# A change to a kernel

A Trainium2 kernel in raw Bass. Each change is traced through the code before it is run; then its result is given, and at the end why.

## The inputs

The reference program's inputs, by name, type and shape:

~~~text
dense_ctx: float32 [512, 16]
ids: int32 [512, 40]
tbl_0: float32 [1000, 64]
tbl_1: float32 [1000, 64]
tbl_2: float32 [1250, 64]
tbl_3: float32 [1000, 64]
tbl_4: float32 [1000, 64]
tbl_5: float32 [125000, 64]
tbl_6: float32 [12500, 64]
tbl_7: float32 [1000, 64]
tbl_8: float32 [12500, 64]
tbl_9: float32 [125000, 64]
tbl_10: float32 [125000, 64]
tbl_11: float32 [12500, 64]
tbl_12: float32 [1000, 64]
tbl_13: float32 [1000, 64]
tbl_14: float32 [1250, 64]
tbl_15: float32 [1250, 64]
tbl_16: float32 [12500, 64]
tbl_17: float32 [1000, 64]
tbl_18: float32 [12500, 64]
tbl_19: float32 [12500, 64]
tbl_20: float32 [1250, 64]
tbl_21: float32 [1000, 64]
tbl_22: float32 [1000, 64]
tbl_23: float32 [1000, 64]
tbl_24: float32 [12500, 64]
tbl_25: float32 [1250, 64]
tbl_26: float32 [1000, 64]
tbl_27: float32 [1250, 64]
tbl_28: float32 [1000, 64]
tbl_29: float32 [1000, 64]
tbl_30: float32 [1000, 64]
tbl_31: float32 [1000, 64]
tbl_32: float32 [1000, 64]
tbl_33: float32 [1000, 64]
tbl_34: float32 [1250, 64]
tbl_35: float32 [1250, 64]
tbl_36: float32 [1000, 64]
tbl_37: float32 [1000, 64]
tbl_38: float32 [12500, 64]
tbl_39: float32 [1000, 64]
W_top1: float32 [796, 512]
b_top1: float32 [512]
W_top2: float32 [512, 256]
b_top2: float32 [256]
W_top3: float32 [256, 1]
L0_rec_W: float32 [780, 64, 64]
~~~

## The kernel

This version passes the check below.

~~~python
from contextlib import ExitStack
import numpy as np
import concourse.bass as bass
from concourse import mybir
ALU = mybir.AluOpType
ACT = mybir.ActivationFunctionType
F32 = mybir.dt.float32
I32 = mybir.dt.int32
P = 128
B = 512
BT = B // P
F = 40
D = 64
NP = F // 2
N_DENSE = 16
N1, N2 = 512, 256
M1, M2 = N1 // P, N2 // P
ONE_HOT_PAIRS = (0, 2, 4, 6)
ONE_HOT_FIELDS = (0, 1, 3, 4, 7, 12, 13, 17)
TABLE_ROWS = 1000
TK = 8
KEPT = ((1, 3, 5, 7), (8, 9, 10, 11))
KEPT_PAIRS = KEPT[0] + KEPT[1]
BY_ACT, BY_POOL, BY_DVE = range(3)
STREAMS = (BY_ACT, BY_POOL, BY_DVE)
ROW_PAIRS = (tuple(range(8, NP)), tuple(range(16, NP)), (14, 15))
KEPT_OF = (0, 1, 1)
ROW_PROD_SLOTS = (4, 2, 1)
ROW_W_SLOTS = 2
ROW_SUMS = 16
ROW_EVERY = (2.15, 1.62)
POOL_EVERY, DVE_EVERY = 2.1, 4
CHUNK = 8
W_SLOTS = 4
Y_SLOTS = 3
G_UNITS = 8
ROW_SLOTS = 4
ROUND = 4
ROW_LAG = 2
BANK_ROUNDS = 8
SUM_LAG = 3
MIX_SLOTS = 2
LEAD = 5
COMES = (0, 2, 1, 4, 3, 6, 5) + tuple(range(7, NP))
EARLY_JOBS = {0: [("look", 0), ("look", 2), ("turn", 1)], 2: [("look", 4)], 5: [("turn", 3)], 9: [("look", 6)],
              15: [("turn", 5)]}
EARLY_PAIRS = 7
LOOK_IN_SUMS = 4
WARM_UP = 17
TK_STEP = 2
TK_STEPS = TK // TK_STEP
ROWS_AT = {0: [(n, i) for n in range(2) for i in range(TK_STEPS)] + [(2, 0), (2, 1), (2, 2)], 1: [(2, 3)],
           3: [(3, 0)], 5: [(3, 1)], 6: [(3, 2)], 8: [(3, 3)]}
PARTIAL_EVERY = 4
SPACER = 128
EVEN_PAIRS, EVEN_UNITS = (9, 10, 11, 12), (16, 52)
CLOSE_GATHERS = 8
def plan_order():
    one_hot, others = list(ONE_HOT_FIELDS), [f for f in range(F) if f not in ONE_HOT_FIELDS]
    return [(one_hot if p // 2 in ONE_HOT_PAIRS else others).pop(0) for p in range(F)]
ORDER = plan_order()
GATHERED = [k for k in range(NP) if k not in ONE_HOT_PAIRS]
def plan_units():
    units = []
    for n, k in enumerate(COMES):
        by_rows = [m for t in STREAMS if k in ROW_PAIRS[t] for m in KEPT[KEPT_OF[t]]]
        own = [("cross", min(m, k), max(m, k)) for m in sorted(COMES[:n]) if m not in by_rows]
        if k == 6:
            own.insert(2, ("inner", 0))
        elif k > 3 and k % 4 == 3:
            own.insert(6, ("inner", k // 4))
        units += own
    start = [units.index(("cross", 0, ROW_PAIRS[t][0])) for t in STREAMS]
    before_pool = start[BY_POOL] - start[BY_ACT]
    behind = [[] for _ in units]
    for t in STREAMS:
        for i in range(BT * len(ROW_PAIRS[t])):
            k, bt = ROW_PAIRS[t][i // BT], i % BT
            if t == BY_ACT:
                at, least = ROW_EVERY[0] * i, 2 * bt
                if at > before_pool:
                    at = before_pool + ROW_EVERY[1] * (i - before_pool / ROW_EVERY[0])
            elif t == BY_POOL:
                at, least = 2 + POOL_EVERY * i, bt + 1
            else:
                at, least = -start[t] % ROUND + DVE_EVERY * i, 0
            behind[max(start[t] + int(at), units.index(("cross", 0, k)) + least)].append(("rows", k, bt, t))
    units = [u for unit, more in zip(units, behind) for u in [unit] + more]
    return units, {k: units.index(("cross", 0, k)) for k in range(1, NP)}
UNITS, FIRST = plan_units()
STEPS = len(UNITS)
SUMMED = [s for s, u in enumerate(UNITS) if u[0] != "rows"]
ROWED = [[s for s, u in enumerate(UNITS) if u[0] == "rows" and u[3] == t] for t in STREAMS]
NUMBER = {s: n for units in (SUMMED, *ROWED) for n, s in enumerate(units)}
CHUNKS = -(-len(SUMMED) // CHUNK)
ROUNDS = -(-len(SUMMED) // ROUND)
SUM_BANKS, ROW_BANKS = (0, 1, 3, 5), (2, 4, 6)
BANKS = 7
PARTIAL_PAIRS = 2
EARLY_BANKS = 2 * PARTIAL_PAIRS
ROW_UNITS = [(k, t) for t in STREAMS for k in ROW_PAIRS[t]]
LAST_OF_GROUP = {(k, t): ROWED[t][BT * ROW_PAIRS[t].index(k) + BT - 1] for k, t in ROW_UNITS}
ROW_GROUPS = sorted(ROW_UNITS, key=LAST_OF_GROUP.get)
Z_TURN_LAG = (16, 10)
BANK_GROUPS = (P // ROW_SUMS, len(ROW_UNITS) - P // ROW_SUMS - 2, 2)
GROUPS_TO = [sum(BANK_GROUPS[:n + 1]) for n in range(3)]
ROW_COLUMNS = ROW_SUMS * len(ROW_GROUPS)
LAST_ROWS = ROW_SUMS * BANK_GROUPS[-1]
DENSE_ROW = 32
Z_TURNS_AT = [LAST_OF_GROUP[ROW_GROUPS[to - 1]] + lag for to, lag in zip(GROUPS_TO, Z_TURN_LAG)] + [STEPS]
assert STEPS == 195 and BANK_ROUNDS * 3 < ROUNDS <= BANK_ROUNDS * 4 and LAST_ROWS == DENSE_ROW and max(BANK_GROUPS) * ROW_SUMS <= P
INNER_AT = {u[1]: s for s, u in enumerate(UNITS) if u[0] == "inner"}
def pairs_of(s):
    unit = UNITS[s]
    if unit[0] == "cross":
        _, m, k = unit
        return [(h, h, hh, 2 * m + h, 2 * k + hh) for h in range(2) for hh in range(2)]
    a = 4 * unit[1]
    return [(n % 2, n // 2, n % 2 ^ n // 2, 2 * (a + n) + n % 2, 2 * (a + n) + 1 - n % 2) for n in range(4)]
def w_columns(s, bank, half):
    at = bank if UNITS[s][0] == "inner" else half
    return slice(D * at, D * at + D)
def bank_of_round(r):
    return SUM_BANKS[r // BANK_ROUNDS]
def z_row(s, bank, half):
    r, u = divmod(NUMBER[s], ROUND)
    return bank_of_round(r), 32 * u + 4 * (r % BANK_ROUNDS) + 2 * bank + half
def row_pairs(k, t):
    return [(h, 2 * n + hh, 2 * k + h, 2 * m + hh)
            for h in range(2) for n, m in enumerate(KEPT[KEPT_OF[t]]) for hh in range(2)]
def row_sum(k, t, h, n):
    return ROW_SUMS * ROW_GROUPS.index((k, t)) + ROW_SUMS // 2 * h + n
def rows_before(n, t):
    return BT * sum(group[1] == t for group in ROW_GROUPS[:GROUPS_TO[n]])
def row_bank(n):
    return slice(ROW_SUMS * (GROUPS_TO[n] - BANK_GROUPS[n]), ROW_SUMS * GROUPS_TO[n])
def plan_jobs():
    jobs_at = [[] for _ in range(STEPS + 1)]
    for at, jobs in EARLY_JOBS.items():
        jobs_at[at] += jobs
    for k in range(EARLY_PAIRS, NP):
        jobs_at[FIRST[k] - LEAD].append(("turn", k))
    for q, s in INNER_AT.items():
        jobs_at[max(FIRST[4 * q + 3], s - 6)].append(("mix", q))
    for pair in range(PARTIAL_PAIRS):
        at = SUMMED[ROUND * BANK_ROUNDS * (2 + pair) - 1] + SUM_LAG + 3
        if pair == 1:
            at = max(at, Z_TURNS_AT[0] + 4)
        for m in range(M1):
            while any(job[0] == "turn" for jobs in jobs_at[at - PARTIAL_EVERY + 1:at + PARTIAL_EVERY] for job in jobs):
                at += 1
            jobs_at[at].append(("partial", pair, m))
            at += PARTIAL_EVERY
    for n, at in enumerate(Z_TURNS_AT):
        jobs_at[at].append(("z_turn", n))
    return jobs_at
JOBS_AT = plan_jobs()
JOBS = [job for at in JOBS_AT for job in at]
TURNS = [job for job in JOBS if job[0] != "mix"]
TURN_SEQ = {job: n for n, job in enumerate(TURNS)}
EARLY_TURNS = sum(job[0] != "mix" for job in JOBS_AT[0])
TURN_BANK = [2 * Y_SLOTS - n if n < EARLY_TURNS else 2 * Y_SLOTS for n in range(len(TURNS))]
TURN_BANK[TURN_SEQ["look", LOOK_IN_SUMS]] = SUMS_BANK = 2 * Y_SLOTS + 1
ON_DVE = [job[0] == "partial" and job[1] > 0 for job in TURNS]
LOOKS = [job[1] for job in TURNS if job[0] == "look"]
def plan_row_groups():
    groups = []
    for n, (k, t) in enumerate(ROW_UNITS):
        j = ROW_PAIRS[t].index(k)
        free = FIRST[EARLY_PAIRS - 1 if t == BY_ACT else ROW_PAIRS[t][0] - 2]
        if j >= ROW_W_SLOTS:
            free = ROWED[t][BT * (j - ROW_W_SLOTS + 1) - 1]
        c = max(c for c in range(CHUNKS) if c < W_SLOTS or SUMMED[CHUNK * (c - W_SLOTS + 1) - 1] <= free)
        groups.append((free, n, c))
    return [(n, c) for _, n, c in sorted(groups)]
ROW_GROUP_AT = plan_row_groups()
assert LOOKS == list(ONE_HOT_PAIRS)
def round_at(s):
    last = s - SUM_LAG
    if last >= 0 and UNITS[last][0] != "rows" and NUMBER[last] % ROUND == ROUND - 1:
        return NUMBER[last] // ROUND
    return None
def plan_dve_sums():
    sums_at = {}
    for row in ROWED[BY_DVE]:
        s = next(s for s in range(row, STEPS) if s not in sums_at and round_at(s) is not None)
        sums_at[s] = row
    return sums_at
DVE_SUMS_AT = plan_dve_sums()
def last_of_round(r):
    return SUMMED[min(ROUND * r + ROUND, len(SUMMED)) - 1]
def dlrm_tower(nc, ids, ids_one_hot, row_numbers, small_tables, tables, dense_t, w_units, w_rows, w1, b1, w2, b2, w3, out):
    ctx = ExitStack()
    with ctx:
        def sb(name, shape, dt=F32):
            return ctx.enter_context(nc.sbuf_tensor(name, shape, dt))
        def ps(name, shape):
            return ctx.enter_context(nc.psum_tensor(name, shape, F32))
        def sem(name):
            return ctx.enter_context(nc.semaphore(name))
        ids_sb = sb("ids_sb", [P, BT, F], I32)
        ident = sb("ident", [P, P])
        selector = sb("selector", [P, 62])
        rows = sb("rows", [P, ROW_SLOTS, BT, 2 * D])
        kept = sb("kept", [P, 2, BT, 4, 2 * D])
        x = sb("x", [P, NP, B])
        numbers = sb("numbers", [P, TK])
        w_sb = sb("w_sb", [P, W_SLOTS, CHUNK * P])
        prod = sb("prod", [P, 2 * G_UNITS, B])
        z_sb = sb("z_sb", [P, BANKS, B])
        w3_sb = sb("w3_sb", [P, M2])
        b1_sb = sb("b1_sb", [P, M1])
        b2_sb = sb("b2_sb", [P, M2])
        x_mix = sb("x_mix", [P, MIX_SLOTS, 2, B])
        spacer = sb("spacer", [P, SPACER])
        with nc.sbuf_tensor("one_hot", [P, 2, TK, B], F32) as one_hot, \
                nc.sbuf_tensor("table", [P, len(LOOKS), 2, TK, D], F32) as table:
            pass
        row_prod = [sb(f"row_prod{t}", [P, ROW_PROD_SLOTS[t], 2, B]) for t in STREAMS]
        w_rows_sb = sb("w_rows_sb", [P, len(STREAMS), ROW_W_SLOTS, B])
        z_rows = sb("z_rows", [P, BT, ROW_COLUMNS])
        w1_sb = sb("w1_sb", [P, BANKS, N1])
        w2_sb = sb("w2_sb", [P, M1, N2])
        partial_sb = sb("partial_sb", [P, M1 - 1, B])
        partial = [partial_sb[:, m, :] for m in range(M1 - 1)] + [z_sb[:, 0, :]]
        ids_all = x[:, NP - 2 * len(LOOKS):NP, :].bitcast(I32)
        h1_sb = prod[:, 0:M1, :]
        h2_sb = prod[:, M1:M1 + M2, :]
        y_sb = prod[0:1, M1 + M2, :]
        y_ps = ps("y_ps", [P, Y_SLOTS, 2, B])
        z_ps = ps("z_ps", [P, B])
        t_ps = ps("t_ps", [P, B])[:]
        def turn_ps(n):
            bank = TURN_BANK[n]
            if bank == SUMS_BANK:
                return z_ps[:]
            return t_ps if bank == 2 * Y_SLOTS else y_ps[:, bank // 2, bank % 2, :]
        h1_ps = [y_ps[:, m // 2, m % 2, :] for m in range(M1)]
        h2_ps = [y_ps[:, 2, m, :] for m in range(M2)]
        out_ps = t_ps[0:1, :]
        ids_loaded = sem("ids_loaded")
        gathered = [sem(f"gathered{s}") for s in range(len(KEPT_PAIRS) + ROW_SLOTS)]
        w_rows_loaded = [[sem(f"w_rows_loaded{t}_{s}") for s in range(ROW_W_SLOTS)] for t in STREAMS]
        w_loaded = [sem(f"w_loaded{s}") for s in range(W_SLOTS)]
        table_loaded = [sem(f"table_loaded{n}") for n in range(len(LOOKS))]
        looked_loaded = [sem(f"looked_loaded{n}") for n in range(len(LOOKS))]
        numbers_loaded = sem("numbers_loaded")
        w1_loaded = sem("w1_loaded")
        mlp_loaded = sem("mlp_loaded")
        dense_loaded = sem("dense_loaded")
        ident_zeroed = sem("ident_zeroed")
        ident_ready = sem("ident_ready")
        spaced = sem("spaced")
        selector_zeroed = sem("selector_zeroed")
        selector_ready = sem("selector_ready")
        z_zeroed = sem("z_zeroed")
        one_hot_made = sem("one_hot_made")
        one_hot_used = sem("one_hot_used")
        turned = sem("turned")
        turn_on_act = sem("turn_on_act")
        turn_on_dve = sem("turn_on_dve")
        mixed = sem("mixed")
        y_ready = sem("y_ready")
        prod_ready = sem("prod_ready")
        round_summed = sem("round_summed")
        rows_by_act = sem("rows_by_act")
        rows_halved = sem("rows_halved")
        rows_by_pool = sem("rows_by_pool")
        rows_by_dve = sem("rows_by_dve")
        rows_summed = (rows_by_act, rows_by_pool, rows_by_dve)
        z_saved = sem("z_saved")
        h1_summed = sem("h1_summed")
        h1_added = sem("h1_added")
        h1_ready = sem("h1_ready")
        h2_summed = sem("h2_summed")
        h2_ready = sem("h2_ready")
        out_summed = sem("out_summed")
        out_ready = sem("out_ready")
        out_stored = sem("out_stored")
        def rows_of(n):
            kept_pairs = len(KEPT_PAIRS)
            if n < kept_pairs:
                return n, 1
            return kept_pairs + (n - kept_pairs) % ROW_SLOTS, (n - kept_pairs) // ROW_SLOTS + 1
        def rows_ap(n, bt):
            place, _ = rows_of(n)
            if n < len(KEPT_PAIRS):
                return kept[:, place // 4, bt, place % 4, :]
            return rows[:, place - len(KEPT_PAIRS), bt, :]
        def wait_turn_done(eng, n):
            if ON_DVE[n]:
                eng.wait_ge(turn_on_dve, sum(ON_DVE[:n + 1]))
            else:
                eng.wait_ge(turn_on_act, n + 1 - sum(ON_DVE[:n + 1]))
        def wait_x(eng, k):
            wait_turn_done(eng, TURN_SEQ["look" if k in ONE_HOT_PAIRS else "turn", k])
        block = ctx.enter_context(nc.Block())
        @block.sync
        def _(sp):
            def load_weights(c):
                if c >= W_SLOTS:
                    sp.wait_ge(y_ready, SUMMED[CHUNK * (c - W_SLOTS + 1) - 1] + 1)
                sp.dma_start(w_sb[:, c % W_SLOTS, :], w_units[c]).then_inc(w_loaded[c % W_SLOTS], 16)
            def load_row_weights(n):
                k, t = ROW_UNITS[n]
                j = ROW_PAIRS[t].index(k)
                if j >= ROW_W_SLOTS:
                    sp.wait_ge(y_ready, ROWED[t][BT * (j - ROW_W_SLOTS + 1) - 1] + 1)
                else:
                    sp.wait_ge(turned, TURN_SEQ["look", LOOKS[-1]] + 1)
                sp.dma_start(w_rows_sb[:, t, j % ROW_W_SLOTS, :],
                             w_rows[n]).then_inc(w_rows_loaded[t][j % ROW_W_SLOTS], 16)
            def load_ids(n):
                for h in range(2):
                    sp.dma_start(ids_all[:, 2 * n + h, :], ids_one_hot[2 * n + h:2 * n + h + 1, :].to_broadcast([P, B])
                                 ).then_inc(looked_loaded[n], 16)
            def load_tables(n):
                for h in range(2):
                    sp.dma_start(table[:, n, h, :, :], small_tables[2 * n + h]).then_inc(table_loaded[n], 16)
            load_ids(0)
            load_tables(0)
            load_ids(1)
            load_tables(1)
            load_weights(0)
            for n in range(2, len(LOOKS)):
                load_ids(n)
                load_tables(n)
            for c in range(1, CHUNKS):
                load_weights(c)
                for n, behind in ROW_GROUP_AT:
                    if behind == c:
                        load_row_weights(n)
                if c == 5:
                    sp.wait_ge(z_zeroed, 1)
                    sp.dma_start(z_sb[DENSE_ROW:DENSE_ROW + N_DENSE, BANKS - 1, :],
                                 dense_t).then_inc(dense_loaded, 16)
                if c == 9:
                    sp.dma_start(w1_sb[:], w1).then_inc(w1_loaded, 16)
                if c == 11:
                    sp.dma_start(w2_sb[:], w2).then_inc(mlp_loaded, 16)
                    sp.dma_start(w3_sb[:], w3).then_inc(mlp_loaded, 16)
                    sp.dma_start(b1_sb[:], b1).then_inc(mlp_loaded, 16)
                    sp.dma_start(b2_sb[:], b2).then_inc(mlp_loaded, 16)
            sp.wait_ge(out_ready, 1)
            sp.dma_start(out.rearrange("b o -> o b"), y_sb).then_inc(out_stored, 16)
            sp.wait_ge(out_stored, 16)
        @block.gpsimd
        def _(pool):
            pool.memset(ident[:], 0.0).then_inc(ident_zeroed, 1)
            pool.wait_ge(ident_zeroed, 1)
            pool.affine_select(out=ident[:], in_=ident[:], compare_op=ALU.not_equal, fill=1.0, base=0,
                               pattern=[[-1, P]], channel_multiplier=1).then_inc(ident_ready, 1)
            def sum_rows(s):
                _, k, bt, t = UNITS[s]
                n, first = NUMBER[s], row_sum(k, t, 0, 0)
                prods = row_prod[t][:, n % ROW_PROD_SLOTS[t]].rearrange("p h (n e) -> p (h n) e", e=D)
                pool.wait_ge(prod_ready, s + 1)
                for level in range(5):
                    half = D >> level + 1
                    pool.tensor_tensor(prods[:, :, 0:half], prods[:, :, 0:half], prods[:, :, half:2 * half],
                                       ALU.add).then_inc(rows_halved, 1)
                    pool.wait_ge(rows_halved, 5 * n + level + 1)
                pool.tensor_tensor(z_rows[:, bt, first:first + ROW_SUMS], prods[:, :, 0], prods[:, :, 1],
                                   ALU.add).then_inc(rows_by_pool, 1)
            pool.wait_ge(ids_loaded, 16)
            summed = pauses = 0
            for n, k in enumerate(GATHERED):
                place, use = rows_of(n)
                if use > 1:
                    pool.wait_ge(turned, TURN_SEQ["turn", GATHERED[n - ROW_SLOTS]] + 1)
                for i in range(2 * BT):
                    h, bt = divmod(i, BT)
                    f = ORDER[2 * k + h]
                    pace, before = 0, summed
                    if k in EVEN_PAIRS:
                        first, stop = EVEN_UNITS
                        at = 2 * BT * EVEN_PAIRS.index(k) + i
                        pace = first + at * (stop - first) // (2 * BT * len(EVEN_PAIRS))
                    elif k > EVEN_PAIRS[-1]:
                        pace = FIRST[k - 2] + i * (FIRST[k - 1] - FIRST[k - 2]) // (2 * BT)
                    while summed < len(ROWED[BY_POOL]) and ROWED[BY_POOL][summed] + 3 <= pace:
                        sum_rows(ROWED[BY_POOL][summed])
                        summed += 1
                    if 2 * BT * n + i >= CLOSE_GATHERS and summed == before:
                        pool.memset(spacer[:], 0.0).then_inc(spaced, 1)
                        pauses += 1
                        pool.wait_ge(spaced, pauses)
                    if pace:
                        pool.wait_ge(y_ready, pace)
                    pool.indirect_dma_start(
                        rows_ap(n, bt)[:, h * D:(h + 1) * D], None, tables[f],
                        bass.IndirectOffsetOnAxis(ap=ids_sb[:, bt, f:f + 1], axis=0),
                    ).then_inc(gathered[place], 16)
            for s in ROWED[BY_POOL][summed:]:
                sum_rows(s)
        @block.scalar
        def _(act):
            def copy_turn(job):
                n = TURN_SEQ[job]
                if job[0] == "partial" and job[1]:
                    return
                act.wait_ge(turned, n + 1)
                if job[0] in ("look", "turn"):
                    act.activation(x[:, job[1], :], turn_ps(n), ACT.Copy).then_inc(turn_on_act, 1)
                elif job[0] == "z_turn":
                    own = row_bank(job[1])
                    own = slice(0, own.stop - own.start)
                    act.activation(z_sb[own, ROW_BANKS[job[1]], :], turn_ps(n)[own, :], ACT.Copy).then_inc(turn_on_act, 1)
                else:
                    act.activation(partial[job[2]], turn_ps(n), ACT.Copy).then_inc(turn_on_act, 1)
            def mix(q):
                if q >= MIX_SLOTS:
                    act.wait_ge(prod_ready, INNER_AT[q - MIX_SLOTS] + 1)
                for n in range(4):
                    k, into, other = 4 * q + n, D * (n % 2 ^ n // 2), D * (1 - n % 2)
                    wait_x(act, k)
                    act.activation(x_mix[into:into + D, q % MIX_SLOTS, n // 2, :], x[other:other + D, k, :],
                                   ACT.Copy).then_inc(mixed, 1)
            def save_bank(r):
                act.wait_ge(round_summed, r + 1)
                act.activation(z_sb[:, bank_of_round(r), :], z_ps[:], ACT.Copy).then_inc(z_saved, 1)
            def sum_rows(s):
                _, k, bt, t = UNITS[s]
                act.wait_ge(prod_ready, s + 1)
                for h in range(2):
                    for n in range(ROW_SUMS // 2):
                        own = row_prod[t][:, NUMBER[s] % ROW_PROD_SLOTS[t], h, D * n:D * n + D]
                        column = row_sum(k, t, h, n)
                        ins = act.activation(own, own, ACT.Copy, accum_out=z_rows[:, bt, column:column + 1])
                ins.then_inc(rows_by_act, 1)
            act.dma_start(numbers[:], row_numbers).then_inc(numbers_loaded, 16)
            act.dma_start(ids_sb[:], ids.rearrange("(t p) f -> p t f", p=P)).then_inc(ids_loaded, 16)
            for s in range(STEPS):
                for job in JOBS_AT[s]:
                    if job[0] == "mix":
                        mix(job[1])
                    else:
                        copy_turn(job)
                if (r := round_at(s)) is not None and r % BANK_ROUNDS == BANK_ROUNDS - 1:
                    save_bank(r)
                if s - ROW_LAG in ROWED[BY_ACT]:
                    sum_rows(s - ROW_LAG)
            save_bank(ROUNDS - 1)
            copy_turn(JOBS_AT[STEPS][0])
            act.wait_ge(mlp_loaded, 64)
            for m in range(M1):
                act.wait_ge(h1_added, m + 1)
                act.activation(h1_sb[:, m, :], partial[m], ACT.Relu, bias=b1_sb[:, m:m + 1]).then_inc(h1_ready, 1)
            for m in range(M2):
                act.wait_ge(h2_summed, m + 1)
                act.activation(h2_sb[:, m, :], h2_ps[m], ACT.Relu, bias=b2_sb[:, m:m + 1]).then_inc(h2_ready, 1)
            act.wait_ge(out_summed, 1)
            act.activation(y_sb, out_ps, ACT.Copy).then_inc(out_ready, 1)
        @block.vector
        def _(dve):
            dve.memset(selector[:], 0.0).then_inc(selector_zeroed, 1)
            dve.memset(z_sb[:, BANKS - 1, :], 0.0).then_inc(z_zeroed, 1)
            dve.wait_ge(selector_zeroed, 1)
            for n in range(2):
                dve.memset(selector[D * n:D * n + D, 30 + n:31 + n], 1.0).then_inc(selector_ready, 1)
            def make_rows(n, step):
                if n == 0 and step == 0:
                    dve.wait_ge(numbers_loaded, 16)
                if step == 0:
                    dve.wait_ge(looked_loaded[n], 32)
                if n > 0 and step < TK_STEPS - 1:
                    dve.wait_ge(one_hot_used, (TK_STEPS - 1) * (n - 1) + step + 1)
                elif n > 0:
                    dve.wait_ge(turned, TURN_SEQ["look", LOOKS[n - 1]] + 1)
                for k in range(TK_STEP * step, TK_STEP * step + TK_STEP):
                    ins = dve.tensor_scalar(one_hot[:, :, k, :], ids_all[:, 2 * n:2 * n + 2, :],
                                            numbers[:, k:k + 1], None, ALU.is_equal)
                ins.then_inc(one_hot_made, 1)
            def add_partial(job):
                n = TURN_SEQ[job]
                dve.wait_ge(turned, n + 1)
                dve.tensor_tensor(partial[job[2]], turn_ps(n), partial[job[2]], ALU.add).then_inc(turn_on_dve, 1)
            def multiply(s):
                unit, n = UNITS[s], NUMBER[s]
                if unit[0] == "rows":
                    t = unit[3]
                    if n >= ROW_PROD_SLOTS[t]:
                        dve.wait_ge(rows_summed[t], n - ROW_PROD_SLOTS[t] + 1)
                    if n == 0:
                        for place in range(4 * KEPT_OF[t], 4 * KEPT_OF[t] + 4):
                            dve.wait_ge(gathered[place], 16 * 2 * BT)
                    leaf = kept[:, KEPT_OF[t], unit[2]:unit[2] + 1, :, :].rearrange("p o n d -> p o (n d)")
                    dve.wait_ge(y_ready, s + 1)
                    dve.tensor_tensor(row_prod[t][:, n % ROW_PROD_SLOTS[t]], y_ps[:, s % Y_SLOTS],
                                      leaf.to_broadcast([P, 2, B]), ALU.mult).then_inc(prod_ready, 1)
                    return
                if n >= G_UNITS:
                    dve.wait_ge(round_summed, (n - G_UNITS) // ROUND + 1)
                if unit[0] == "cross":
                    if unit[1] == 0:
                        wait_x(dve, unit[2])
                    leaf = x[:, unit[2]:unit[2] + 1, :].to_broadcast([P, 2, B])
                else:
                    dve.wait_ge(mixed, 4 * unit[1] + 4)
                    leaf = x_mix[:, unit[1] % MIX_SLOTS, :, :]
                at = 2 * (n % G_UNITS)
                dve.wait_ge(y_ready, s + 1)
                dve.tensor_tensor(prod[:, at:at + 2, :], y_ps[:, s % Y_SLOTS], leaf, ALU.mult).then_inc(prod_ready, 1)
            def sum_rows(s):
                _, k, bt, t = UNITS[s]
                first = row_sum(k, t, 0, 0)
                dve.wait_ge(prod_ready, s + 1)
                dve.tensor_reduce(z_rows[:, bt, first:first + ROW_SUMS],
                                  row_prod[t][:, NUMBER[s] % ROW_PROD_SLOTS[t]].rearrange("p h (n e) -> p (h n) e", e=D),
                                  mybir.AxisListType.X, ALU.add).then_inc(rows_by_dve, 1)
            for s in range(STEPS):
                for n, step in ROWS_AT.get(s, ()):
                    make_rows(n, step)
                for job in JOBS_AT[s]:
                    if job[0] == "partial" and job[1]:
                        add_partial(job)
                multiply(s)
                if s in DVE_SUMS_AT:
                    sum_rows(DVE_SUMS_AT[s])
            for m in range(M1):
                dve.wait_ge(h1_summed, m + 1)
                dve.tensor_tensor(partial[m], h1_ps[m], partial[m], ALU.add).then_inc(h1_added, 1)
        @block.tensor
        def _(pe):
            def look_up(pair, dst):
                n = LOOKS.index(pair)
                pe.wait_ge(table_loaded[n], 32)
                for k in range(TK):
                    if k % TK_STEP == 0:
                        pe.wait_ge(one_hot_made, TK_STEPS * n + k // TK_STEP + 1)
                    for h in range(2):
                        ins = pe.matmul(dst[D * h:D * h + D, :], table[:, n, h, k, :], one_hot[:, h, k, :],
                                        start=(k == 0), stop=(k == TK - 1))
                    if k == TK - 1:
                        ins.then_inc(turned, 1)
                    elif k % TK_STEP == TK_STEP - 1:
                        ins.then_inc(one_hot_used, 1)
            def turn(job):
                n = TURN_SEQ[job]
                dst = turn_ps(n)
                if TURN_BANK[n] in TURN_BANK[:n]:
                    wait_turn_done(pe, max(i for i in range(n) if TURN_BANK[i] == TURN_BANK[n]))
                if job[0] == "look":
                    look_up(job[1], dst)
                elif job[0] == "turn":
                    at = GATHERED.index(job[1])
                    place, use = rows_of(at)
                    pe.wait_ge(gathered[place], 16 * 2 * BT * use)
                    for bt in range(BT):
                        ins = pe.transpose(dst[:, P * bt:P * bt + P], rows_ap(at, bt), ident[:])
                    ins.then_inc(turned, 1)
                elif job[0] == "z_turn":
                    own = row_bank(job[1])
                    for t in STREAMS:
                        if rows_before(job[1], t):
                            pe.wait_ge(rows_summed[t], rows_before(job[1], t))
                    for bt in range(BT):
                        ins = pe.transpose(dst[0:own.stop - own.start, P * bt:P * bt + P], z_rows[:, bt, own], ident[:])
                    ins.then_inc(turned, 1)
                else:
                    _, pair, m = job
                    if m == 0:
                        if pair == 0:
                            pe.wait_ge(w1_loaded, 16)
                        pe.wait_ge(z_saved, 2 + pair)
                        if pair == 1:
                            wait_turn_done(pe, TURN_SEQ["z_turn", 0])
                    for b in (2 * pair, 2 * pair + 1):
                        ins = pe.matmul(dst, w1_sb[:, b, P * m:P * m + P], z_sb[:, b, :],
                                        start=(b % 2 == 0), stop=(b % 2 == 1))
                    ins.then_inc(turned, 1)
            def multiply(s):
                unit, c = UNITS[s], NUMBER[s] // CHUNK
                if unit[0] == "rows":
                    if unit[2] == 0:
                        j, t = ROW_PAIRS[unit[3]].index(unit[1]), unit[3]
                        pe.wait_ge(w_rows_loaded[t][j % ROW_W_SLOTS], 16 * (j // ROW_W_SLOTS + 1))
                elif NUMBER[s] % CHUNK == 0:
                    pe.wait_ge(w_loaded[c % W_SLOTS], 16 * (c // W_SLOTS + 1))
                if s >= Y_SLOTS:
                    pe.wait_ge(prod_ready, s - Y_SLOTS + 1)
                elif any(bank // 2 == s for bank in TURN_BANK[:EARLY_TURNS]):
                    wait_turn_done(pe, max(n for n in range(EARLY_TURNS) if TURN_BANK[n] // 2 == s))
                at, slot = P * (NUMBER[s] % CHUNK), s % Y_SLOTS
                low, high = slice(0, D), slice(D, P)
                if unit[0] == "rows":
                    _, k, bt, t = unit
                    place = ROW_PAIRS[t].index(k) % ROW_W_SLOTS
                    for h, own in enumerate((low, high)):
                        ins = pe.matmul(y_ps[:, slot, h, :], x[own, k, P * bt:P * bt + P],
                                        w_rows_sb[own, t, place, :], start=True, stop=True)
                    ins.then_inc(y_ready, 1)
                    return
                if unit[0] == "cross":
                    _, m, k = unit
                    if m == 0:
                        wait_x(pe, k)
                    if s == 0:
                        wait_x(pe, 0)
                    for h, own in enumerate((low, high)):
                        ins = pe.matmul(y_ps[:, slot, h, :], w_sb[own, c % W_SLOTS, at:at + P], x[own, m, :],
                                        start=True, stop=True)
                    ins.then_inc(y_ready, 1)
                    return
                for bank in range(2):
                    for h, own in enumerate((low, high)):
                        ins = pe.matmul(y_ps[(low, high)[h ^ bank], slot, bank, :],
                                        w_sb[own, c % W_SLOTS, at + D * bank:at + D * bank + D],
                                        x[own, 4 * unit[1] + 2 * bank + h, :], start=True, stop=True)
                ins.then_inc(y_ready, 1)
            def sum_round(r):
                units = range(ROUND * r, min(ROUND * r + ROUND, len(SUMMED)))
                pe.wait_ge(prod_ready, last_of_round(r) + 1)
                if r == 0:
                    pe.wait_ge(selector_ready, 2)
                    wait_turn_done(pe, TURN_SEQ["look", LOOK_IN_SUMS])
                elif r % BANK_ROUNDS == 0:
                    pe.wait_ge(z_saved, r // BANK_ROUNDS)
                row = 4 * (r % BANK_ROUNDS)
                for n in range(2):
                    for u in units:
                        last = n == 1 and (r % BANK_ROUNDS == BANK_ROUNDS - 1 or u + ROUND >= len(SUMMED))
                        q = 32 * (u % ROUND)
                        ins = pe.matmul(z_ps[q:q + 32, :], selector[:, 30 - row - 2 * n:62 - row - 2 * n],
                                        prod[:, 2 * (u % G_UNITS) + n, :],
                                        start=(n == 0 and row == 0), stop=last)
                ins.then_inc(round_summed, 1)
            def first_layer(b, m):
                if m == 0 and b in ROW_BANKS:
                    wait_turn_done(pe, TURN_SEQ["z_turn", ROW_BANKS.index(b)])
                elif m == 0:
                    pe.wait_ge(z_saved, SUM_BANKS.index(b) + 1)
                if m == 0 and b == BANKS - 1:
                    pe.wait_ge(dense_loaded, 16)
                own = slice(0, P)
                if b == BANKS - 1:
                    own = slice(0, DENSE_ROW + N_DENSE)
                elif b in ROW_BANKS:
                    own = slice(0, ROW_SUMS * BANK_GROUPS[ROW_BANKS.index(b)])
                return pe.matmul(h1_ps[m], w1_sb[own, b, P * m:P * m + P], z_sb[own, b, :],
                                 start=(b == EARLY_BANKS), stop=(b == BANKS - 1))
            pe.wait_ge(ident_ready, 1)
            for _ in range(WARM_UP):
                pe.matmul(z_ps[:, 0:P], ident[:], ident[:], start=True, stop=True)
            for s in range(STEPS):
                for job in JOBS_AT[s]:
                    if job[0] != "mix":
                        turn(job)
                multiply(s)
                if (r := round_at(s)) is not None:
                    sum_round(r)
            for r in range(ROUNDS - 1):
                if last_of_round(r) + SUM_LAG >= STEPS:
                    sum_round(r)
            assert STEPS % Y_SLOTS == 0
            pe.wait_ge(prod_ready, STEPS - 2)
            for m in range(2):
                first_layer(EARLY_BANKS, m)
            sum_round(ROUNDS - 1)
            pe.wait_ge(prod_ready, STEPS)
            for m in range(2, M1):
                first_layer(EARLY_BANKS, m)
            turn(JOBS_AT[STEPS][0])
            for b in range(EARLY_BANKS + 1, BANKS):
                for m in range(M1):
                    ins = first_layer(b, m)
                    if b == BANKS - 1:
                        ins.then_inc(h1_summed, 1)
            pe.wait_ge(mlp_loaded, 64)
            for k in range(M1):
                pe.wait_ge(h1_ready, k + 1)
                for m in range(M2):
                    ins = pe.matmul(h2_ps[m], w2_sb[:, k, P * m:P * m + P], h1_sb[:, k, :],
                                    start=(k == 0), stop=(k == M1 - 1))
                    if k == M1 - 1:
                        ins.then_inc(h2_summed, 1)
            for k in range(M2):
                pe.wait_ge(h2_ready, k + 1)
                ins = pe.matmul(out_ps, w3_sb[:, k:k + 1], h2_sb[:, k, :], start=(k == 0), stop=(k == M2 - 1))
            ins.then_inc(out_summed, 1)
def pair_numbers():
    return {p: n for n, p in enumerate(zip(*np.triu_indices(F, k=1)))}
def lay_out_units(w):
    number = pair_numbers()
    laid = np.zeros((CHUNKS, P, CHUNK, P), w.dtype)
    for s in SUMMED:
        c, at = divmod(NUMBER[s], CHUNK)
        for rows, bank, half, i, j in pairs_of(s):
            i, j = ORDER[i], ORDER[j]
            m = w[number[(i, j)]] if i < j else w[number[(j, i)]].T
            laid[c, D * rows:D * rows + D, at, w_columns(s, bank, half)] = m
    return laid.reshape(CHUNKS, P, CHUNK * P)
def lay_out_rows(w):
    number = pair_numbers()
    laid = np.zeros((len(ROW_UNITS), P, B), w.dtype)
    for at, (k, t) in enumerate(ROW_UNITS):
        for h, n, i, j in row_pairs(k, t):
            i, j = ORDER[i], ORDER[j]
            laid[at, D * h:D * h + D, D * n:D * n + D] = w[number[(i, j)]] if i < j else w[number[(j, i)]].T
    return laid
def lay_out_top1(w):
    number = pair_numbers()
    laid = np.zeros((P, BANKS, N1), w.dtype)
    for s in SUMMED:
        for _, bank, half, i, j in pairs_of(s):
            z_bank, row = z_row(s, bank, half)
            i, j = ORDER[i], ORDER[j]
            laid[row, z_bank] = w[number[(min(i, j), max(i, j))]]
    for k, t in ROW_UNITS:
        for h, n, i, j in row_pairs(k, t):
            bank = next(n for n in range(3) if ROW_GROUPS.index((k, t)) < GROUPS_TO[n])
            i, j = ORDER[i], ORDER[j]
            laid[row_sum(k, t, h, n) - row_bank(bank).start, ROW_BANKS[bank]] = w[number[(min(i, j), max(i, j))]]
    laid[DENSE_ROW:DENSE_ROW + N_DENSE, BANKS - 1] = w[len(number):]
    return laid
def lay_out_table(t):
    laid = np.zeros((P * TK, D), t.dtype)
    laid[:TABLE_ROWS] = t
    return laid.reshape(P, TK, D)
def kernel(**inputs):
    import concourse.bacc as _bacc
    from concourse.bass_utils import run_bass_kernel_spmd as _run
    a = {name: np.ascontiguousarray(x) for name, x in inputs.items()}
    gathered = [f for f in range(F) if f not in ONE_HOT_FIELDS]
    arrays = {
        "in_ids": a["ids"],
        "in_ids_one_hot": np.ascontiguousarray(a["ids"][:, ONE_HOT_FIELDS].T),
        "in_row_numbers": np.arange(P * TK, dtype=np.float32).reshape(P, TK),
        "in_small_tables": np.stack([lay_out_table(a[f"tbl_{f}"]) for f in ONE_HOT_FIELDS]),
        **{f"in_tbl_{f}": a[f"tbl_{f}"] for f in gathered},
        "in_dense_t": np.ascontiguousarray(a["dense_ctx"].T),
        "in_w_units": lay_out_units(a["L0_rec_W"]),
        "in_w_rows": lay_out_rows(a["L0_rec_W"]),
        "in_w1": lay_out_top1(a["W_top1"]),
        "in_b1": np.ascontiguousarray(a["b_top1"].reshape(M1, P).T),
        "in_w2": np.ascontiguousarray(a["W_top2"].reshape(M1, P, N2).transpose(1, 0, 2)),
        "in_b2": np.ascontiguousarray(a["b_top2"].reshape(M2, P).T),
        "in_w3": np.ascontiguousarray(a["W_top3"].reshape(M2, P).T),
    }
    nc = _bacc.Bacc("TRN2", target_bir_lowering=False, num_devices=1)
    ap = {name: nc.dram_tensor(name, x.shape, mybir.dt.from_np(x.dtype), kind="ExternalInput").ap()
          for name, x in arrays.items()}
    out = nc.dram_tensor("out_y", (B, 1), F32, kind="ExternalOutput").ap()
    dlrm_tower(nc, ap["in_ids"], ap["in_ids_one_hot"], ap["in_row_numbers"], ap["in_small_tables"],
               {f: ap[f"in_tbl_{f}"] for f in gathered}, ap["in_dense_t"], ap["in_w_units"], ap["in_w_rows"],
               ap["in_w1"], ap["in_b1"], ap["in_w2"], ap["in_b2"], ap["in_w3"], out)
    r = _run(nc, [arrays], core_ids=[0])
    return r.results[0]["out_y"]
~~~

## The check

Each version is built for the chip and then run in the instruction-level simulator with its race detector on. The run must end, and the outputs must be finite and agree with the reference within bounds. A version can fail by a data race, a semaphore race, a deadlock, NaN or inf, wrong values, a read of memory that it has not written, or a refusal by the build. The simulator fills memory that was never written with NaN and refuses most reads of bytes that still belong to an earlier tile. The race detector takes semaphore waits and drains, with what follows from them, as order. Queue order serves between TensorE's matmuls and transposes, except in the row-tile case below; on another engine it does not order a compute instruction's write after an earlier compute instruction's read, whatever the distance. It also counts as data races, when nothing orders them, two engines on one PSUM bank and 32-partition quadrant, reads included; two matmuls from different row tiles of one tiling mode into one bank and quadrant; and two Pool instructions in which different Q7 cores both read or both write the same 16 partitions, the cores being counted from each operand's start partition. A wait on an engine's compute instruction covers its earlier compute instructions. Most reads of SBUF or PSUM bytes last written under another tensor's name are refused, padding included.

## Change 1, to the kernel above

~~~diff
--- before.py
+++ after.py
@@ -23,13 +23,13 @@
 KEPT_PAIRS = KEPT[0] + KEPT[1]
 BY_ACT, BY_POOL, BY_DVE = range(3)
 STREAMS = (BY_ACT, BY_POOL, BY_DVE)
-ROW_PAIRS = (tuple(range(8, NP)), tuple(range(16, NP)), (14, 15))
+ROW_PAIRS = (tuple(range(8, NP)), tuple(range(14, NP)), (12, 13))
 KEPT_OF = (0, 1, 1)
 ROW_PROD_SLOTS = (4, 2, 1)
 ROW_W_SLOTS = 2
 ROW_SUMS = 16
-ROW_EVERY = (2.15, 1.62)
-POOL_EVERY, DVE_EVERY = 2.1, 4
+ROW_SHIFT = (0, 2, 0)
+ROW_EVERY = (3.4, 4.6, 6)
 CHUNK = 8
 W_SLOTS = 4
 Y_SLOTS = 3
@@ -53,7 +53,7 @@
            3: [(3, 0)], 5: [(3, 1)], 6: [(3, 2)], 8: [(3, 3)]}
 PARTIAL_EVERY = 4
 SPACER = 128
-EVEN_PAIRS, EVEN_UNITS = (9, 10, 11, 12), (16, 52)
+EVEN_PAIRS, EVEN_UNITS = ((9, 10, 11, 12), (13, 14, 15, 16, 17, 18, 19)), ((16, 52), (52, 125))
 CLOSE_GATHERS = 8
 def plan_order():
     one_hot, others = list(ONE_HOT_FIELDS), [f for f in range(F) if f not in ONE_HOT_FIELDS]
@@ -61,31 +61,26 @@
 ORDER = plan_order()
 GATHERED = [k for k in range(NP) if k not in ONE_HOT_PAIRS]
 def plan_units():
-    units = []
+    units, waiting, due = [], [[] for _ in STREAMS], [0] * len(STREAMS)
     for n, k in enumerate(COMES):
         by_rows = [m for t in STREAMS if k in ROW_PAIRS[t] for m in KEPT[KEPT_OF[t]]]
         own = [("cross", min(m, k), max(m, k)) for m in sorted(COMES[:n]) if m not in by_rows]
         if k == 6:
             own.insert(2, ("inner", 0))
         elif k > 3 and k % 4 == 3:
-            own.insert(6, ("inner", k // 4))
-        units += own
-    start = [units.index(("cross", 0, ROW_PAIRS[t][0])) for t in STREAMS]
-    before_pool = start[BY_POOL] - start[BY_ACT]
-    behind = [[] for _ in units]
-    for t in STREAMS:
-        for i in range(BT * len(ROW_PAIRS[t])):
-            k, bt = ROW_PAIRS[t][i // BT], i % BT
-            if t == BY_ACT:
-                at, least = ROW_EVERY[0] * i, 2 * bt
-                if at > before_pool:
-                    at = before_pool + ROW_EVERY[1] * (i - before_pool / ROW_EVERY[0])
-            elif t == BY_POOL:
-                at, least = 2 + POOL_EVERY * i, bt + 1
-            else:
-                at, least = -start[t] % ROUND + DVE_EVERY * i, 0
-            behind[max(start[t] + int(at), units.index(("cross", 0, k)) + least)].append(("rows", k, bt, t))
-    units = [u for unit, more in zip(units, behind) for u in [unit] + more]
+            own.insert(min(6, len(own)), ("inner", k // 4))
+        for t in STREAMS:
+            if k in ROW_PAIRS[t]:
+                if k == ROW_PAIRS[t][0]:
+                    due[t] = len(units) + 1 + ROW_SHIFT[t]
+                waiting[t] += [("rows", k, bt, t) for bt in range(BT)]
+        for unit in own:
+            units.append(unit)
+            for t in STREAMS:
+                if waiting[t] and len(units) >= due[t]:
+                    units.append(waiting[t].pop(0))
+                    due[t] += ROW_EVERY[t]
+    assert not any(waiting)
     return units, {k: units.index(("cross", 0, k)) for k in range(1, NP)}
 UNITS, FIRST = plan_units()
 STEPS = len(UNITS)
@@ -102,13 +97,13 @@
 LAST_OF_GROUP = {(k, t): ROWED[t][BT * ROW_PAIRS[t].index(k) + BT - 1] for k, t in ROW_UNITS}
 ROW_GROUPS = sorted(ROW_UNITS, key=LAST_OF_GROUP.get)
 Z_TURN_LAG = (16, 10)
-BANK_GROUPS = (P // ROW_SUMS, len(ROW_UNITS) - P // ROW_SUMS - 2, 2)
+BANK_GROUPS = (P // ROW_SUMS, P // ROW_SUMS, len(ROW_UNITS) - 2 * P // ROW_SUMS)
 GROUPS_TO = [sum(BANK_GROUPS[:n + 1]) for n in range(3)]
 ROW_COLUMNS = ROW_SUMS * len(ROW_GROUPS)
 LAST_ROWS = ROW_SUMS * BANK_GROUPS[-1]
-DENSE_ROW = 32
+DENSE_ROW = 64
 Z_TURNS_AT = [LAST_OF_GROUP[ROW_GROUPS[to - 1]] + lag for to, lag in zip(GROUPS_TO, Z_TURN_LAG)] + [STEPS]
-assert STEPS == 195 and BANK_ROUNDS * 3 < ROUNDS <= BANK_ROUNDS * 4 and LAST_ROWS == DENSE_ROW and max(BANK_GROUPS) * ROW_SUMS <= P
+assert STEPS == 195 and BANK_ROUNDS * 3 < ROUNDS <= BANK_ROUNDS * 4 and max(BANK_GROUPS) * ROW_SUMS <= P
 INNER_AT = {u[1]: s for s, u in enumerate(UNITS) if u[0] == "inner"}
 def pairs_of(s):
     unit = UNITS[s]
@@ -182,8 +177,8 @@
     return None
 def plan_dve_sums():
     sums_at = {}
-    for row in ROWED[BY_DVE]:
-        s = next(s for s in range(row, STEPS) if s not in sums_at and round_at(s) is not None)
+    for row, end in zip(ROWED[BY_DVE], ROWED[BY_DVE][1:] + [STEPS]):
+        s = next((s for s in range(row, end) if round_at(s) is not None), end - 1)
         sums_at[s] = row
     return sums_at
 DVE_SUMS_AT = plan_dve_sums()
@@ -372,12 +367,10 @@
                     h, bt = divmod(i, BT)
                     f = ORDER[2 * k + h]
                     pace, before = 0, summed
-                    if k in EVEN_PAIRS:
-                        first, stop = EVEN_UNITS
-                        at = 2 * BT * EVEN_PAIRS.index(k) + i
-                        pace = first + at * (stop - first) // (2 * BT * len(EVEN_PAIRS))
-                    elif k > EVEN_PAIRS[-1]:
-                        pace = FIRST[k - 2] + i * (FIRST[k - 1] - FIRST[k - 2]) // (2 * BT)
+                    for pairs, (first, stop) in zip(EVEN_PAIRS, EVEN_UNITS):
+                        if k in pairs:
+                            at = 2 * BT * pairs.index(k) + i
+                            pace = first + at * (stop - first) // (2 * BT * len(pairs))
                     while summed < len(ROWED[BY_POOL]) and ROWED[BY_POOL][summed] + 3 <= pace:
                         sum_rows(ROWED[BY_POOL][summed])
                         summed += 1
~~~

### Trace

1. Hunks in order.
   - Constants: `ROW_PAIRS` gives Pool pairs 14..19 and DVE pairs 12, 13. `ROW_EVERY` is now per stream, and `ROW_SHIFT` is new.
   - `EVEN_PAIRS`/`EVEN_UNITS` become two ranges, which pace the gathers.
   - `plan_units` interleaves greedily through `due` and `waiting`, so many step indices move.
   - `BANK_GROUPS` and `DENSE_ROW = 64` change z_rows columns, z_sb bank 6 and the w1 layout. One assert term goes.
   - `plan_dve_sums` picks new steps for the DVE reduces.
   - The Pool gather pacing (`y_ready` waits) changes.

2. Counts. Crosses are 190 - (48+24+8) = 110, plus 5 inner gives 115 summed. Row units are 4*(12+6+2) = 80. The total is 195, so the assert holds. `ROUNDS` = 29 (24 < 29 <= 32) and `CHUNKS` = 15. Groups are (8, 8, 4), at most 128 rows.

3. `plan_units` by hand. The first 30 units are unchanged and FIRST[8] = 30.
   - ACT `due` starts at 31: rows at 31, 35, 38, 42, then 45, 48, 52, 55, 59, 62, 66, 69, 72, 76, 79, 84.
   - DVE `due` is 64: rows at 64, 70, 77, 82, 89, 95, 101, 108.
   - Pool `due` is 83: rows at 85, 88, 94, 98, 104, 107, 111, 116, 121, ..., 152, ..., 172, then four for pair 19 ending at 189.
   - ACT ends at 191. The last units 192..194 are crosses. `assert not any(waiting)` holds.
   - FIRST[9..19] = 36, 43, 51, 63, 71, 80, 96, 117, 133, 153, 173. My guess is that float rounding at exact ties moves a row by one unit at most.

4. Can a row unit read x[k] before it is turned? PE's row branch has no `wait_x`. Rows are popped only after `units.append(unit)`, and the first own unit is `("cross", 0, k)`, which has `wait_x(pe, k)`. PE runs in order. Closed.

5. Space: z_rows grows from 4608 to 5120 bytes. Before the aliased region: 640+512+248+8192+16384+40960+32+16384+32768+14336+8+16+8+8192+512 = 139192. After it: 28672+12288+5120+14336+4096+6144 = 70656. The total is 209848, under about 208 KiB (the Trainium skill's SBUF page), leaving about 3,000 for small padding.

6. Aliasing. The table spans 171960..188344 and z_rows now 180152..185272, with w1_sb from 185272. w1 loads at c == 9, after `y_ready` reached SUMMED[47]+1 = 55, and the last look-up is at step 9. First row weights wait for `turned` of the last look. z_rows writers wait on `prod_ready` of later steps. All writes precede reads under the new names, because each z_turn reads only columns whose groups are counted.

7. Gather pacing. Pairs 13..19 have 56 gathers, pace 52 + at*73//56. Last paces: 61, 71, 81, 92, 102, 113, 123. Turn steps FIRST-5: 66, 75, 91, 112, 128, 148, 168. Every pace is at or below its turn step, so PE has issued that many units already. Pairs 9..12 end at 23, 32, 41, 50 against turns 31, 38, 46, 58. Slot reuse: pair 16 waits for turn 12 (step 58), and pair 19 for turn 15 (step 91). No cycle.

8. Pool sums between gathers. Row s is summed once pace >= s+3, before a gather whose turn lies later than s, so `prod_ready` s+1 cannot depend on it. DVE's third Pool row (94) needs one sum (85), done at pace 86. This order holds onward. `rows_halved` values follow `NUMBER` 0..23, and each level is waited.

9. DVE sums. `round_at` hits 70, 77, 84, 95, 108, 118. The plan gives 69, 70, 77, 84, 94, 95, 107, 108: distinct, each before the next DVE row. The single slot needs `rows_by_dve` >= n, which is always issued earlier. The reduce waits for its own multiply through `prod_ready`.

10. SP order. `ROW_GROUP_AT` is sorted by free, and `c` is the largest chunk whose wait is not past `free`, so waits are monotone. Before w1 the largest possible is below SUMMED[55] = 67. w1 is needed at step 87. A group j load waits for the last unit of group j-2, before group j starts.

11. z_turns. Sorted groups put five ACT, one Pool, two DVE groups in the first bank (last 108), so the turn is at 124 and waits 20, 4, 8. Pool's fourth row (98) is summed at pace 101, a `y_ready` PE has passed. The second ends at 164, turn at 174, waits 40, 16, 8. The third is at 195, waiting for 48, 24, 8. ACT's loop reaches row 191 at s = 193.

12. Partials. Pair 0: SUMMED[63] = 81, at 87, 95, 99, 103. Bank 1 is saved at step 84. Pair 1: SUMMED[95] = 156, at 162, 172, 176, 180. The save is at 159 and z_turn 0 at 124. t_ps writes wait for the previous reader through `wait_turn_done`, whether on ACT or DVE. DVE's final add on `partial[m]` follows its earlier one by way of z_turn 2's wait on `turn_on_dve` and then `h1_summed`.

13. Tail rounds. Round 27 ends at SUMMED[111] = 190 and is summed at 193. Round 28 has units 112..114. Quadrant 3 stops at u = 111, since 111+4 >= 115. `save_bank(28)` comes after `sum_round(28)`. `first_layer(4, 0..1)` uses slot 0, free at `prod_ready` 193.

14. Is the dropped `LAST_ROWS == DENSE_ROW` still true? It is 16*4 = 64 = 64. z_turn 2 writes partitions 0..63, dense fills 64..79, and the matmul reads slice(0, 80), all written. `lay_out_top1` uses the same constants. The other h1 matmuls have K = 128, and this one starts at row 0 like them. `own` for bank 4 is 128 rows.

15. Ring of prod slots. Unit n waits for round (n-8)//4, summed by PE no later than SUMMED[n-5]+3, which is before SUMMED[n]. Mix jobs at 54, 108, 178 follow the copies of their pairs and wait for inner q-2. Closed.

16. Weighing: no count, slot or wait breaks. The riskiest new access is the Pool row stream that shares its queue with paced gathers, closed by `ROWED[BY_POOL][summed] + 3 <= pace` with paces below each turn step. The forecast is a pass.

Verdict before the run: it passes the check (chance of passing: 89 in 100).

### Result

The version passed the check.

## Why change 1 passed

A near version deadlocked:

~~~text
DeadlockException: Deadlock detected!
simulate(): machine quiescent with 34 timeline(s) still parked — deadlock:
  core 0 I-108: parked on SemWait { wait: SyncWait { sync_type: semaphore, id: 147, ant_name: Some("y_ready"), wait_mode: sem_ge_imm, wait_value: Some(82), wait_reg: None }, receive_overhead_ns: 0 }
  core 0 I-1404: parked on SemWait { wait: SyncWait { sync_type: semaphore, id: 148, ant_name: Some("prod_ready"), wait_mode: sem_ge_imm, wait_value: Some(73), wait_reg: None }, receive_overhead_ns: 8 }
[cut]
~~~

From that version to this one:

~~~diff
--- before.py
+++ after.py
@@ -178,6 +178,6 @@
 def plan_dve_sums():
     sums_at = {}
-    for row in ROWED[BY_DVE]:
-        s = next(s for s in range(row, STEPS) if s not in sums_at and round_at(s) is not None)
+    for row, end in zip(ROWED[BY_DVE], ROWED[BY_DVE][1:] + [STEPS]):
+        s = next((s for s in range(row, end) if round_at(s) is not None), end - 1)
         sums_at[s] = row
     return sums_at
~~~

The DVE row stream has a single product slot (`ROW_PROD_SLOTS` = 4, 2, 1). In `multiply`, each later DVE row therefore first waits for `rows_summed[t]` to reach `n`. The same queue issues the reduce that raises it, after `multiply(s)` of its step. By the code, the sum of one DVE row must be planned at a step before the next DVE row.

DVE rows now stand at 64, 70, 77, 82, 89, 95, 101, 108. After row 64 the first step where `round_at` is not None is 70, since SUMMED[55] = 67 and 67 + 3 = 70. The near version's `range(row, STEPS)` therefore put the sum of row 64 behind `multiply(70)`, which was itself waiting for that sum.

The message fits. With `prod_ready` stopped at 70, ACT's sum of row 72 parks on 73. SP's load of chunk 11 parks on SUMMED[63] + 1 = 82. These two owners are likely, as the message names no engine, and DVE's own wait is not in the printed part.

The passing version searches only `range(row, end)` and falls back to `end - 1`. That gives 69, 70, 77, 84, 94, 95, 107, 108, each before the next row.

On a chip. No chip run of this version is shown, and a pass in the simulator leaves that open.

The trace in hindsight. The forecast was right. Step 9 decided it: it listed the planned sums and tested them against the single slot and `rows_by_dve`. Recounting gives the same eight steps, and 69, 94 and 107 come from `end - 1`. Step 16 nevertheless named the Pool stream as the riskiest place, while the near run failed in the DVE plan. Step 8 is false in "done at pace 86": the paces there are 85, 87 and 88, so the sum of row 85 is issued once pace 88 is computed, after the wait for 87; its conclusion stands. Step 3's "by one unit at most" rested on a guess about rounding: at the tie at 82 it moves a row by two. The pass settles the space total with unprinted padding and, in the simulator, the gather pacing.

To carry over. When row units are re-spaced in a kernel where one queue both fills and frees a single slot, list the planned step of each freeing reduce and check that it falls strictly before the next fill on that queue, especially where the plan snaps to another schedule such as `round_at`.
